# A change to a kernel

A Trainium2 kernel in raw Bass. Each change is traced through the code before it is run; then its result is given, and at the end why.

## The inputs

From the reference program:

~~~python
kernel_name = 'mk_decoder_preln_d1_seqx_r4_06ee3f'
~~~

The reference program's inputs, by name, type and shape:

~~~text
x: float32 [2, 1024, 256]
ctx_1024: float32 [2, 77, 256]
mask_BxS2_ik0: int32 [2, 77]
L0_attn_W_in: float32 [256, 4096]
L0_attn_b_in: float32 [4096]
L0_attn_W_out: float32 [1024, 256]
L0_attn_b_out: float32 [256]
L0_xattn_Wq: float32 [256, 256]
L0_xattn_bq: float32 [256]
L0_xattn_Wk: float32 [256, 256]
L0_xattn_bk: float32 [256]
L0_xattn_Wv: float32 [256, 256]
L0_xattn_bv: float32 [256]
L0_xattn_Wo: float32 [256, 256]
L0_xattn_bo: float32 [256]
L0_ffn_gate_w: float32 [8, 256]
L0_ffn_rms_w: float32 [256]
L0_ffn_W1: float32 [8, 704, 256]
L0_ffn_W2: float32 [8, 704, 256]
L0_ffn_W3: float32 [8, 256, 704]
~~~

## The kernel

This version passes the check below. Parts that the changes do not touch are left out, as marked.

~~~python
from contextlib import ExitStack
import concourse.bass as bass
from concourse import mybir
ALU = mybir.AluOpType
ACT = mybir.ActivationFunctionType
AX = mybir.AxisListType
F32 = mybir.dt.float32
F32R = mybir.dt.float32r
BF16 = mybir.dt.bfloat16
U32 = mybir.dt.uint32
P = 128
B, T, D = 2, 1024, 256
H, DH = 16, 64
DC = D // P
NT = B * T // P
SB = T // P
HALF = T // 2
PAIRS = B * H // 2
QP = H // 2
NB = 2 * SB
NA = (SB - 2)
ROOTS = ((0, 2), (2, 4), (4, 6), (6, 7), (7, 8))
LOGS = ((0, 1), (1, 2), (2, 4), (4, 6), (6, 8))
def parts_until(parts, block):
    return next(i + 1 for i, (_, end) in enumerate(parts) if block < end)
EPS_D, EPS_LN, EPS_RMS = 1e-4, 1e-5, 1e-6
XH, XD = 16, D // 16
KC = 77
HPB = 4
HPC = XH // DC
LOGITS = ((0, 0, 0, 6), (1, 0, 6, 2), (1, 2, 8, 4), (2, 0, 12, 4))
LBANKS = ((0, 0, 6), (1, 6, 6), (2, 12, 4))
E, DE = 8, 704
NC = -(-DE // P)
DEH = DE // 2
ET = 2 * NT + E
NEG = -1e9
C_ID, C_SQ, C_ONES, C_SK, C_ROWS, C_LO, C_HM, C_IOTA, C_UNIT, C_W = 0, 128, 256, 320, 322, 323, 324, 332, 340, 341
R_TRI, R_ONES, R_POS, R_TILE, R_STEP, R_EXCL, R_SIGN, R_TOK = 0, P, 2 * P, 3 * P, 3 * P + ET, 3 * P + ET + NT, 3 * P + ET + NT + 9 * E, 3 * P + ET + NT + 10 * E
R_LANE = R_TOK + NT
R_PAD = R_LANE + 1
R_W = R_PAD + 1
# ... lines 43 to 70 left out
def program(nc, x, ctx_t, mask, w_in, b_in, w_out, w_x, b_cols, rows_in, gate_w, w1, w2, w3, consts, r_consts, out):
    with ExitStack() as ctx:
        def sb(name, shape, dt=F32):
            return ctx.enter_context(nc.sbuf_tensor(name, shape, dt))
        def psum(name, shape, dt=F32):
            return ctx.enter_context(nc.psum_tensor(name, shape, dt))
        def sem(name):
            return ctx.enter_context(nc.semaphore(name))
        ps_s = psum("ps_s", [P, 2, T])
        ps_o = psum("ps_o", [P, T])
        ps_p = psum("ps_p", [P, T])
        h_t = nc.dram_tensor("h_t", [PAIRS, P, T], F32, kind="Internal").ap()
        y_rows = nc.dram_tensor("y_rows", [NT * P + P, D], F32, kind="Internal").ap()
        acc = nc.dram_tensor("acc", [NT * P + P, D], F32, kind="Internal").ap()
# ... lines 85 to 101 left out
        q_hi = sb("q_hi", [P, T], F32R)
        k_hi = sb("k_hi", [P, T], F32R)
# ... lines 104 to 115 left out
        q32, k32, q_sq, v_t = qk, norms, qk_sq, qk_sq
# ... lines 117 to 159 left out
        def take(n):
            room_at[0] += n
            return room[:, room_at[0] - n:room_at[0]]
# ... lines 163 to 224 left out
        S_ = type("Sems", (), s)
        ident = cst[:, C_ID:C_ID + P]
        C_IN, CST_IN = 16 * (DC + 4 + 1 + 4 + 1 + 1), 16 * (1 + 8)
# ... lines 228 to 230 left out
        def _(sp):
            sp.dma_start(x_first[0], x[0].rearrange("(n p) d -> p n d", p=P)).then_inc(S_.x_in, 16)
            sp.dma_start(cst[:], consts).then_inc(S_.cst_in, 16)
            def load_weights(p, q, kind, raw, landed, split):
                if not (isinstance(p, int) and p == 0):
                    sp.wait_ge(S_.x_in, 16)
                    sp.wait_ge(split, 2 * p)
                src = w_in.rearrange("(c p) (q h k n) -> p c q h k n", p=P, h=2, k=2, n=P)
                for c in range(DC):
                    sp.dma_start(raw[:, c], src[:, c, bass.ds(q, 1), :, kind, :].rearrange(
                        "p q h n -> p (q h) n")).then_inc(landed, 16)
            def load_qk(p, q):
                load_weights(p, q, 0, raw_qk, S_.qk_in, S_.wqk_ok)
            def load_vg(p, q):
                load_weights(p, q, 1, raw_vg, S_.vg_in, S_.wvg_ok)
            def store_pair(p):
                sp.wait_ge(S_.x_in, 16)
                sp.wait_ge(S_.h_ok, p + 1)
                sp.dma_start(h_t[bass.ds(p, 1)].rearrange("a p t -> p (a t)"), o_raw[:]).then_inc(S_.h_out, 16)
# ... lines 250 to 288 left out
            for p in range(PAIRS - 4, PAIRS - 1):
                store_pair(p)
            sp.wait_ge(S_.av_blk, SB * (PAIRS - 1) + 4)
            sp.wait_ge(S_.add_ok, NA * (PAIRS - 1) + 2)
            sp.wait_ge(S_.addb_ok, NA * (PAIRS - 1) + 2)
            sp.dma_start(x_sb, x.rearrange("b (n p) d -> p (b n) d", p=P)).then_inc(S_.x2_in, 16)
            sp.wait_ge(S_.av_blk, SB * PAIRS)
            sp.wait_ge(S_.add_ok, NA * PAIRS)
            sp.wait_ge(S_.addb_ok, NA * PAIRS)
            sp.dma_start(rc, r_consts).then_inc(S_.rc_in, 16)
            sp.dma_start(w_o, w_out.rearrange("(q p) n -> p q n", p=P)).then_inc(S_.wo_in, 16)
            def load_tile(i):
                src = h_t.rearrange("(b q) p t -> b p q t", b=B)[bass.ds((i >> 3) & 1, 1), :, :, bass.ds((i & 7) * P, P)]
                sp.dma_start(h_tile, src.rearrange("b p q t -> p (b q) t")).then_inc(S_.ht_in, 16)
            def store_rows(i):
                sp.wait_ge(S_.x_in, 16)
                sp.wait_ge(S_.y_ok, i + 1)
                sp.dma_start(y_rows[bass.ds(i * P, P)], y_n).then_inc(S_.yr_out, 16)
                sp.wait_ge(S_.base_ok, i + 1)
                base_rows = x_sb[:, bass.ds(i, 1), :].rearrange("p a d -> p (a d)")
                sp.dma_start(acc[bass.ds(i * P, P)], base_rows).then_inc(S_.ab_out, 16)
            def load_expert(e, slot):
                for k, w in enumerate((w1, w2)):
                    sp.dma_start(w12[:, slot, k], w[bass.ds(e, 1)].rearrange("e (c p) n -> p (e c) n", p=P)).then_inc(S_.e_in, 16)
                sp.dma_start(w3_sb[:, slot, 0:NC - 1], w3[bass.ds(e, 1), 0:(NC - 1) * P].rearrange(
                    "e (n p) d -> p (e n) d", p=P)).then_inc(S_.e_in, 16)
                sp.dma_start(w3_sb[0:DE - (NC - 1) * P, slot, NC - 1], w3[bass.ds(e, 1), (NC - 1) * P:DE].rearrange(
                    "e p d -> p (e d)")).then_inc(S_.e_in, 16)
# ... lines 317 to 350 left out
        def _(pe):
# ... lines 352 to 378 left out
            def project_step(out, hi, lo, p, k, i):
                th, n, c = i // (3 * DC), i // DC % 3, i % DC
                w, xn_part = ((hi, xn_hi), (lo, xn_hi), (hi, xn_lo))[n]
                tok = ((p >> 3) & 1) * T + th * HALF
                return pe.matmul(out[:, th * HALF:(th + 1) * HALF], w[:, c, k, :], xn_part[:, c, bass.ds(tok, HALF)],
                                 start=n == c == 0, stop=n == 2 and c == DC - 1)
            STEPS = 2 * 3 * DC
            def project_qk(p, i0, i1, rows_before):
                for i in range(i0, i1):
# ... lines 388 to 393 left out
                    if i == STEPS:
                        pe.wait_ge(S_.q_ok, p + 1)
                    mm = project_step(ps_p, wqk_hi, wqk_lo, p, i // STEPS, i % STEPS)
                    if i == STEPS - 1:
# ... lines 398 to 400 left out
            def project_first():
                pe.wait_ge(S_.wqk_ok, 2)
                for k, out in enumerate((ps_p, ps_s[:, 1])):
                    for i in range(STEPS):
                        if k == 0 and i % (STEPS // 2) == 0:
                            pe.wait_ge(S_.xnt_ok, 2 + 2 * (i // (STEPS // 2)))
                        mm = project_step(out, wqk_hi, wqk_lo, 0, k, i)
                    mm.then_inc((S_.q_proj, S_.k_proj)[k], 1)
            def norm_q(n):
                pe.wait_ge(S_.sqq_ok, n + 1)
                if not (isinstance(n, int) and n == 0):
                    pe.wait_ge(S_.max_ok, NB * n - 1)
                for th in range(2):
                    t = slice(th * HALF, (th + 1) * HALF)
                    mm = pe.matmul(ps_s[:, 0, t], cst[:, C_SQ:C_SQ + P], q_sq[:, t], start=True, stop=True)
                mm.then_inc(S_.norm_mm, 1)
            def norm_k(n, out):
                pe.wait_ge(S_.sqk_ok, n + 1)
                if not (isinstance(n, int) and n == 0):
                    pe.wait_ge(S_.qn_ok, n + 1)
                for b in range(SB):
                    mm = pe.matmul(out[:, 2 * b:2 * b + 2], k_sq[:, b * P:(b + 1) * P], cst[:, C_SK:C_SK + 2], start=True, stop=True)
                mm.then_inc(S_.k2_mm, 1)
            def project_v(n, keys):
                pe.wait_ge(S_.wvg_ok, 2 * n + 2)
                if keys is not None:
                    pe.wait_ge(S_.k_cp, keys)
                else:
                    pe.wait_ge(S_.q_ok, 1)
                for i in range(STEPS):
                    mm = project_step(ps_p, wvg_hi, wvg_lo, n, 0, i)
                mm.then_inc(S_.v_proj, 1)
            def project_g(n, out, keys=None):
                if keys is not None:
                    pe.wait_ge(S_.k_cp, keys)
                else:
                    pe.wait_ge(S_.max_ok, NB * n + NB)
                for i in range(STEPS):
                    mm = project_step(out, wvg_hi, wvg_lo, n, 1, i)
                mm.then_inc(S_.g_proj, 1)
            def turn_v(n):
                pe.wait_ge(S_.vt_ok, n + 1)
                if isinstance(n, int) and n == 0:
                    pe.wait_ge(S_.k2_ok, 1)
                else:
                    pe.wait_ge(S_.oraw_ok, n)
                for b in range(SB):
                    mm = pe.transpose(ps_o[:, b * P:(b + 1) * P], v_t[:, b * P:(b + 1) * P], ident)
                mm.then_inc(S_.v_turned, 1)
            def distances(n, b):
# ... lines 451 to 462 left out
                for th in range(2):
                    if fill and b:
                        pe.wait_ge((S_.fill_ok, S_.max_ok)[th], (b, 2 * b)[th])
                    t = slice(th * HALF, (th + 1) * HALF)
                    terms = ((k_hi[:, s_blk], q_hi), (k_hi[:, s_blk], q_lo), (k_lo[:, s_blk], q_hi), (k_n[:], q_n))
                    for i, (k, q) in enumerate(terms):
                        for h in range(2):
# ... lines 470 to 473 left out
                if not fill:
                    mm.then_inc(S_.s_ready, 1)
            def values(n, b):
                if b == 0:
                    pe.wait_ge(S_.v_ok, n + 1)
                if b in [start for start, _ in LOGS]:
                    pe.wait_ge(S_.w_ok, len(LOGS) * n + parts_until(LOGS, b))
                for th in range(2):
                    t = slice(th * HALF, (th + 1) * HALF)
                    for h in range(2):
                        r = slice(h * DH, (h + 1) * DH)
                        mm = pe.matmul(ps_o[r, t], v_pair[:, b, r], wts[:, h, b, t], start=b == 0, stop=b == SB - 1)
                mm.then_inc(S_.av_blk, 1)
            def row_sums(n, turned):
                pe.wait_ge(S_.add_ok, NA * (n + 1))
                pe.wait_ge(S_.addb_ok, NA * (n + 1))
                if turned:
                    pe.wait_ge(S_.vt_ok, n + 2)
                else:
                    pe.wait_ge(S_.rln_ok, n)
                for th in range(2):
                    t = slice(th * HALF, (th + 1) * HALF)
                    for h in range(2):
                        mm = pe.matmul(ps_p[h * DH:(h + 1) * DH, t], cst[:, C_ONES:C_ONES + DH], acc_w[:, h, t], start=True, stop=True)
                mm.then_inc(S_.sum_mm, 1)
            def pair(p, first=False, ahead=2):
                if ahead == 0:
                    context()
                for b in range(SB):
                    values(p, b)
                    if ahead == 2 and b >= 2:
                        project_qk(p + 2, 4 * (b - 2), 4 * (b - 1), None if first else p)
                    if ahead >= 1:
                        distances(p + 1, b)
                if ahead >= 1:
                    if ahead == 1:
                        pe.wait_ge(S_.rln_ok, p)
                    project_v(p + 1, p + 3 if ahead == 2 else PAIRS)
                    if ahead == 2:
                        norm_q(p + 2)
                    project_g(p + 1, ps_s[:, 1])
                    turn_v(p + 1)
                row_sums(p, ahead >= 1)
                if ahead == 2:
                    norm_k(p + 2, ps_s[:, 0])
            pe.wait_ge(S_.cst_in, CST_IN)
# ... lines 520 to 524 left out
            norm_k(0, ps_o)
            for b in range(SB):
                distances(0, b)
                if b == 0:
# ... lines 529 to 539 left out
            norm_k(1, ps_s[:, 0])
            pair(0, first=True)
            with pe.Fori(1, PAIRS - 2) as p:
                pair(p)
            pair(PAIRS - 2, ahead=1)
            pair(PAIRS - 1, ahead=0)
            bank_a, bank_b, bank_x = ps_o[:, 0:512], ps_o[:, 512:1024], ps_s[:, 1, 512:1024]
            def attn_out(i, part, n):
                if part == 0:
                    if n == 0:
                        pe.wait_ge(S_.oraw_ok, PAIRS)
                        pe.wait_ge(S_.wo_in, 16)
                    else:
                        pe.wait_ge(S_.x1_ok, i)
                    pe.wait_ge(S_.ht_in, 16 * (i + 1))
                for q in range(part * H // 4, (part + 1) * H // 4):
                    mm = pe.matmul(bank_a[:, 0:D], h_tile[:, q, :], w_o[:, q, :], start=q == 0, stop=q == H // 2 - 1)
                if part:
                    mm.then_inc(S_.y_mm, 1)
            def turn_x(i, n):
                pe.wait_ge(S_.xn2_ok, i + 1)
                if 1 <= n <= 2:
                    pe.wait_ge(S_.qt_ok, i)
                if n >= 3:
                    pe.wait_ge(S_.gl_ok, i - 2)
                for c in range(DC):
                    mm = pe.transpose(bank_b[:, c * P:(c + 1) * P], xn2[:, c * P:(c + 1) * P], ident)
                mm.then_inc(S_.xt_mm, 1)
            def query(i):
                pe.wait_ge(S_.xnt2_ok, i + 1)
                for c in range(DC):
                    for cc in range(DC):
                        mm = pe.matmul(bank_b[:, c * P:(c + 1) * P], w_x_sb[:, 0, cc, c * P:(c + 1) * P], xn2_t[:, cc, :],
                                       start=cc == 0, stop=cc == DC - 1)
                mm.then_inc(S_.q_mm, 1)
            def logits(i, n):
# ... lines 576 to 581 left out
                for bank, at, h, heads in LOGITS:
                    c, h0 = h // HPC, h % HPC
                    rhs = k_blk[:, bass.ds(((i >> 3) & 1) * DC + c, 1), h0:h0 + heads, :].rearrange("p a h k -> p (a h k)")
                    at = (bank % 2) * HALF + at * KC
                    mm = pe.matmul(ps_s[:, bank // 2, at:at + heads * KC], q_t[:, c, :], rhs, start=True, stop=True)
                mm.then_inc(S_.lg_mm, 1)
            def turn_p(i, k, n):
                if k == 0:
                    pe.wait_ge(S_.exp_ok, i + 1)
                    if n == 0:
                        pe.wait_ge(S_.rln_ok, PAIRS)
                if n >= 1 or k >= 2:
                    pe.wait_ge((S_.pta_ok, S_.ptd_ok)[k % 2], 2 * i + k // 2)
                for j in range(HPB):
                    mm = pe.transpose(ps_p[0:KC, (k % 2) * HALF + j * P:(k % 2) * HALF + (j + 1) * P], lg[:, HPB * k + j, :], ident)
                mm.then_inc(S_.pt_mm, 1)
            def x_values(i, n):
                if n >= 1:
                    pe.wait_ge(S_.x2_ok, i)
                pe.wait_ge(S_.pta_ok, 2 * i + 2)
                pe.wait_ge(S_.ptd_ok, 2 * i + 2)
                for h in range(XH):
                    mm = pe.matmul(bank_x[:, h * (XD + 1):(h + 1) * (XD + 1)], p_t[:, h, :],
                                   v_x[:, bass.ds((i >> 3) & 1, 1), h, :], start=True, stop=True)
                mm.then_inc(S_.avx_mm, 1)
            def turn_o(i):
                pe.wait_ge(S_.o_ok, i + 1)
                for c in range(DC):
                    mm = pe.transpose(bank_x[:, c * P:(c + 1) * P], o_x.rearrange("p h d -> p (h d)")[:, c * P:(c + 1) * P], ident)
                mm.then_inc(S_.ot_mm, 1)
            def x_out(i):
                pe.wait_ge(S_.ot_ok, i + 1)
                for c in range(DC):
                    mm = pe.matmul(bank_x[:, 0:D], o_t[:, c, :], w_x_sb[:, 3, c, :], start=c == 0, stop=c == DC - 1)
                mm.then_inc(S_.out_mm, 1)
            def turn_y(i, queries):
                pe.wait_ge(S_.y_ok, i + 1)
                if queries:
                    pe.wait_ge(S_.qt_ok, i + 3)
                for c in range(DC):
                    mm = pe.transpose(bank_b[:, c * P:(c + 1) * P], y_n[:, c * P:(c + 1) * P], ident)
                mm.then_inc(S_.yt_mm, 1)
            def gates(i):
                pe.wait_ge(S_.yt_ok, i + 1)
                for c in range(DC):
                    mm = pe.matmul(bank_b[:, 0:E], y_tile[:, c, :], gate_sb[:, c, :], start=c == 0, stop=c == DC - 1)
                mm.then_inc(S_.gl_mm, 1)
            def step(t, n, s1=True, s2=True, s3=True, s4=True):
                if s3:
                    turn_p(t - 2, 0, n - 2)
# ... lines 632 to 654 left out
            for t in range(4):
                step(t, t, s2=t >= 1, s3=t >= 2, s4=t >= 3)
            with pe.Fori(4, NT) as t:
                step(t, 4)
            for t in range(NT, NT + 3):
                step(t, 4, s1=False, s2=t <= NT, s3=t <= NT + 1)
            pe.wait_ge(S_.rc_in, 16)
            pe.wait_ge(S_.a_ok, 1)
            pe.wait_ge(S_.l_ok, NT)
            rank = ps_s[:, 0, 0:(NT + 1) * E]
            a_flat = a17.rearrange("p n e -> p (n e)")
            pe.matmul(rank, sums[:, 0:P], a_flat, start=True, stop=True)
            for j in range(1, NT + 1):
                mm = pe.matmul(rank[:, j * E:], sums[:, P:2 * P], a_flat[:, 0:(NT + 1 - j) * E], start=False,
                               stop=True, skip_group_check=True)
            mm.then_inc(S_.rank_mm, 1)
            pe.wait_ge(S_.oh2_ok, 1)
# ... lines 672 to 675 left out
            def turn_in(i, par, k):
                pe.wait_ge((S_.yg_even, S_.yg_odd)[par], 16 * (k + 1))
                if not (isinstance(i, int) and i == 0):
                    pe.wait_ge(S_.ytt_ok, i)
                for c in range(DC):
                    mm = pe.transpose(ps_o[:, c * P:(c + 1) * P], y_in[:, par, c * P:(c + 1) * P], ident)
                mm.then_inc(S_.yt2_mm, 1)
            def up_gate(i, par, j, slot, lead):
                if not lead:
                    pe.wait_ge(S_.hm_ok, 2 * i + j - 1)
                for k in range(2):
                    for c in range(DC):
                        mm = pe.matmul(ps_s[:, k, j * HALF:j * HALF + DEH], y_tt[:, par, c],
                                       w12[:, bass.ds(slot, 1), k, c, j * DEH:(j + 1) * DEH], start=c == 0, stop=c == DC - 1)
                mm.then_inc(S_.ug_mm, 1)
# ... lines 691 to 703 left out
            def down(i, par, slot, lead):
                pe.wait_ge(S_.hta_ok, i + 1)
                pe.wait_ge(S_.htd_ok, i + 1)
                if not lead:
                    pe.wait_ge(S_.o_ok2, i)
                for n in range(NC):
                    m = min(P, DE - n * P)
                    mm = pe.matmul(ps_o[:, HALF:HALF + D], h_tt[0:m, par, n], w3_sb[0:m, bass.ds(slot, 1), n],
                                   start=n == 0, stop=n == NC - 1)
                mm.then_inc(S_.w3_mm, 1)
            def slot_of(i):
                return pe.value_load(tab_i[0:1, bass.ds(ET + i, 1)], min_val=0, max_val=1)
            def expert_tile(i, par, k, n, last=False):
                slot = slot_of(i)
                count = pe.value_load(tab_i[0:1, bass.ds(i, 1)], min_val=64, max_val=64 * E)
# ... lines 719 to 742 left out
            mm.then_inc(S_.wslot_mm, 1)
            with pe.Fori(1, pairs - 1) as k:
                expert_tile(2 * k, 0, k, 2)
                expert_tile(2 * k + 1, 1, k, 2)
            expert_tile(2 * pairs - 2, 0, pairs - 1, 2)
            expert_tile(2 * pairs - 1, 1, pairs - 1, 2, last=True)
            turn_h(2 * pairs - 1, 1, False)
            down(2 * pairs - 1, 1, slot_of(2 * pairs - 1), False)
        @block.vector
        def _(dve):
# ... lines 753 to 758 left out
            def row_stats(b):
                dve.wait_ge((S_.x_in, S_.xb_in)[b], 16)
                for i in range(SB):
                    bn = dve.bn_stats(stats[:, b * SB + i, :], x_first[b][:, i, :])
                bn.then_inc(S_.stats_ok, 1)
            def row_aggr(b):
                dve.wait_ge(S_.stats_ok, b + 1)
                for i in range(b * SB, (b + 1) * SB):
                    bn = dve.bn_aggr(mean_var[:, i, :], stats[:, i, :])
                bn.then_inc(S_.aggr_ok, 1)
            def row_rstd(b):
                dve.wait_ge(S_.std_ok, b + 1)
                dve.reciprocal(rstd[:, b * SB:(b + 1) * SB], std[:, b * SB:(b + 1) * SB]).then_inc(S_.rstd_ok, 1)
            def turned_low(k):
                n, c = k // DC, k % DC
                src = ps_s[:, k // 2, (k % 2) * HALF:(k % 2 + 1) * HALF] if n < 2 else ps_o[:, (k % 2) * HALF:(k % 2 + 1) * HALF]
                dve.wait_ge(S_.xh_ok, k + 1)
                dve.tensor_tensor(xn_lo[:, c, n * HALF:(n + 1) * HALF], src, xn_hi[:, c, n * HALF:(n + 1) * HALF].bitcast(F32),
                                  ALU.subtract).then_inc(S_.xnt_ok, 1)
# ... lines 778 to 780 left out
            dve.wait_ge(S_.rstd_ok, 1)
            for i in range(SB):
                bn = dve.tensor_scalar(xn[0][:, i, :], x_first[0][:, i, :], mean_var[:, i, 0:1], rstd[:, i:i + 1],
                                       ALU.subtract, ALU.mult)
# ... lines 785 to 794 left out
            def bias(k, p):
                return b_pair[:, k, bass.ds(p & (QP - 1), 1)]
            def copy_q(n):
                dve.wait_ge(S_.q_proj, n + 1)
                if not (isinstance(n, int) and n == 0):
                    dve.wait_ge(S_.sqq_ok, n)
                dve.tensor_scalar(q32[:], ps_p[:], bias(0, n), -2.0, ALU.add, ALU.mult).then_inc(S_.q_ok, 1)
            def copy_k(n):
                dve.wait_ge(S_.k_proj, n + 1)
                if not (isinstance(n, int) and n == 0):
                    dve.wait_ge(S_.sqk_ok, n)
                dve.tensor_scalar(k32[:], ps_s[:, 1] if isinstance(n, int) and n == 0 else ps_p[:], bias(1, n), None, ALU.add).then_inc(S_.k_cp, 1)
            def split_high(n):
                dve.wait_ge(S_.q_ok, n + 1)
                dve.wait_ge(S_.k_cp, n + 1)
                dve.tensor_copy(q_hi[:], q32[:])
                dve.tensor_copy(k_hi[:], k32[:]).then_inc(S_.hi_ok, 1)
            def split_low(n):
                dve.wait_ge(S_.hi_ok, n + 1)
                dve.tensor_tensor(q_lo[:], q32[:], q_hi[:].bitcast(F32), ALU.subtract)
                dve.tensor_tensor(k_lo[:], k32[:], k_hi[:].bitcast(F32), ALU.subtract).then_inc(S_.split_ok, 1)
            def norm_rows(n):
                dve.wait_ge(S_.norm_mm, n + 1)
                dve.tensor_copy(q_n[:], ps_s[:, 0]).then_inc(S_.qn1, 1)
                dve.wait_ge(S_.qn1, n + 1)
                dve.scalar_tensor_tensor(out=q_n[:], in0=q_n[:].bitcast(F32), scalar=cst[:, C_LO:C_LO + 1], in1=ps_s[:, 0],
                                         op0=ALU.mult, op1=ALU.add).then_inc(S_.qn_ok, 1)
            def copy_k2(n):
                dve.wait_ge(S_.k2_mm, n + 1)
                dve.tensor_copy(k2[:], ps_o[:, 0:NB] if isinstance(n, int) and n == 0 else ps_s[:, 0, 0:NB]).then_inc(S_.k2_ok, 1)
            def copy_vt(n, normed):
                dve.wait_ge(S_.v_proj, n + 1)
                dve.wait_ge(S_.norm_mm, normed)
                dve.tensor_scalar(v_t[:], ps_p[:], bias(2, n), None, ALU.add).then_inc(S_.vt_ok, 1)
            def copy_g(n):
                dve.wait_ge(S_.g_proj, n + 1)
                g = vg[:, bass.ds(n & 1, 1)].rearrange("p a t -> p (a t)")
                dve.tensor_scalar(g, ps_p[:] if isinstance(n, int) and n == 0 else ps_s[:, 1], bias(3, n), None, ALU.add).then_inc(S_.g_ok, 1)
            def copy_v(n):
                dve.wait_ge(S_.v_turned, n + 1)
                dve.tensor_copy(v_pair.rearrange("p b d -> p (b d)"), ps_o[:]).then_inc(S_.v_ok, 1)
            def copy_values(n):
                dve.wait_ge(S_.av_blk, SB * (n + 1))
                if not (isinstance(n, int) and n == 0):
                    dve.wait_ge(S_.h_out, 16 * n)
                dve.tensor_copy(o_raw[:], ps_o[:]).then_inc(S_.oraw_ok, 1)
            def add_first(n):
                dve.wait_ge(S_.w_ok, len(LOGS) * n + parts_until(LOGS, 1))
                if not (isinstance(n, int) and n == 0):
                    dve.wait_ge(S_.sum_mm, n)
                for h in range(2):
                    dve.tensor_tensor(acc_w[:, h], wts[:, h, 0], wts[:, h, 1], ALU.add).then_inc(S_.add0_ok, 1)
            def add_second(n, b):
                dve.wait_ge(S_.w_ok, len(LOGS) * n + parts_until(LOGS, b))
                if b == 2:
                    dve.wait_ge(S_.add0_ok, 2 * n + 2)
                else:
                    dve.wait_ge(S_.addb_ok, NA * n + b - 2)
                dve.tensor_tensor(acc_w[:, 1], acc_w[:, 1], wts[:, 1, b], ALU.add).then_inc(S_.addb_ok, 1)
            def guard(n, b, free):
                if not (isinstance(n, int) and n == 0) and b <= 1:
                    dve.wait_ge(S_.add0_ok, 2 * n)
                if free is not None:
                    dve.wait_ge(S_.addb_ok, free)
                dve.wait_ge(S_.s_ready, SB * (n - 1) + b + 1)
                if free is not None:
                    dve.wait_ge(S_.add_ok, free)
                for h in range(2):
                    dve.tensor_scalar(wts[:, h, b, :], ps_s[:, h, :], k2[:, 2 * b + h:2 * b + h + 1], 0.0,
                                      ALU.add, ALU.max).then_inc(S_.max_ok, 1)
            def guard_halves(b):
                for th in range(2):
                    t = slice(th * HALF, (th + 1) * HALF)
                    dve.wait_ge(S_.fill_s, 2 * b + th + 1)
                    for h in range(2):
                        g = dve.tensor_scalar(wts[:, h, b, t], ps_s[:, h, t], k2[:, 2 * b + h:2 * b + h + 1], 0.0, ALU.add, ALU.max)
                        if th:
                            g.then_inc(S_.max_ok, 1)
                        elif h:
                            g.then_inc(S_.fill_ok, 1)
            def gate(n):
                dve.wait_ge(S_.gr_ok, n + 1)
                dve.wait_ge(S_.oraw_ok, n + 1)
                g = vg[:, bass.ds(n & 1, 1)].rearrange("p a t -> p (a t)")
                dve.tensor_tensor(o_raw[:], o_raw[:], g, ALU.mult).then_inc(S_.h_ok, 1)
            def context():
                dve.wait_ge(S_.c_in, C_IN)
                dve.tensor_scalar(mask_f[:].rearrange("p b k -> p (b k)"), mask_i[:], NEG, None, ALU.mult)
                dve.wait_ge(S_.kv_mm, 1)
                for b in range(B):
                    for c in range(DC):
                        kk = dve.tensor_scalar(k_raw[:, b * DC + c], ps_s[:, 0, (b * DC + c) * KC:(b * DC + c + 1) * KC],
                                               b_qk_x[:, DC + c:DC + c + 1], None, ALU.add)
                kk.then_inc(S_.k_ok, 1)
                dve.wait_ge(S_.k_ok, 1)
                for bc in range(B * DC):
                    dve.tensor_tensor(k_blk[:, bc], k_raw[:, bc].unsqueeze(1).broadcast_to([P, HPC, KC]),
                                      cst[:, C_HM:C_HM + HPC].unsqueeze(2).broadcast_to([P, HPC, KC]), ALU.mult)
                for b in range(B):
                    vv = dve.tensor_tensor(v_x[:, b, :, 0:XD], ps_s[0:KC, 0, HALF + b * D:HALF + (b + 1) * D].rearrange("p (h d) -> p h d", d=XD),
                                           brow[0:KC, 1].rearrange("p (h d) -> p h d", d=XD), ALU.add)
                vv.then_inc(S_.kv_ok, 1)
            def pair(p, first=False, ahead=2):
                if ahead >= 1:
                    dve.wait_ge(S_.k2_ok, p + 2)
                add_first(p)
                if ahead == 0:
                    context()
                for b in range(SB):
                    if b == 6 and not first:
                        gate(p - 1)
                    if b == 4 and ahead == 2:
                        copy_q(p + 2)
                    if b == 7 and ahead == 2:
                        copy_k(p + 2)
                    if b >= 2:
                        add_second(p, b)
                    if ahead >= 1:
                        guard(p + 1, b, NA * p + (b - 1) if b >= 2 else None)
                copy_values(p)
                if ahead == 2:
                    split_high(p + 2)
                if ahead >= 1:
                    copy_vt(p + 1, p + 3 if ahead == 2 else PAIRS)
                if ahead == 2:
                    norm_rows(p + 2)
                if ahead >= 1:
                    copy_g(p + 1)
                    copy_v(p + 1)
                if ahead == 2:
                    split_low(p + 2)
                    copy_k2(p + 2)
            row_stats(1)
            copy_q(0)
            row_aggr(1)
            copy_k(0)
            row_rstd(1)
            split_low(0)
            norm_rows(0)
            copy_k2(0)
            copy_vt(0, 1)
            for b in range(SB):
                if b == 4:
                    dve.wait_ge(S_.zero_out, 32)
                guard_halves(b)
                if b == 0:
                    copy_v(0)
                if b == 3:
                    copy_q(1)
                    turned_low(4)
                    turned_low(5)
                if b == 4:
                    turned_low(6)
                    turned_low(7)
            copy_k(1)
            split_high(1)
            norm_rows(1)
            copy_g(0)
            split_low(1)
            copy_k2(1)
            pair(0, first=True)
            with dve.Fori(1, PAIRS - 2) as p:
                pair(p)
            pair(PAIRS - 2, ahead=1)
            pair(PAIRS - 1, ahead=0)
            dve.wait_ge(S_.x2_in, 16)
            dve.tensor_tensor(x_sb, x_sb, brow[:, 0:1].broadcast_to([P, NT, D]), ALU.add).then_inc(S_.xb_ok, 1)
            bank_a, bank_b, bank_x = ps_o[:, 0:512], ps_o[:, 512:1024], ps_s[:, 1, 512:1024]
            def xt(i):
                return x_sb[:, bass.ds(i, 1), :].rearrange("p a d -> p (a d)")
# ... lines 965 to 978 left out
            def norm_x(i, n):
                dve.wait_ge(S_.r1_ok, i + 1)
                dve.wait_ge(S_.mv_ok, i + 1)
                if n >= 1:
                    dve.wait_ge(S_.xt_mm, i)
                dve.tensor_scalar(xn2, x1s, mv2[:, 0, 0:1], r2[:, 0:1], ALU.subtract, ALU.mult).then_inc(S_.xn2_ok, 1)
            def copy_xt(i):
                dve.wait_ge(S_.xt_mm, i + 1)
                dve.tensor_copy(xn2_t.rearrange("p c t -> p (c t)"), bank_b[:, 0:D]).then_inc(S_.xnt2_ok, 1)
            def copy_xq(i):
                dve.wait_ge(S_.q_mm, i + 1)
                for c in range(DC):
                    q = dve.tensor_scalar(q_t[:, c], bank_b[:, c * P:(c + 1) * P], b_qk_x[:, c:c + 1], XD ** -0.5, ALU.add, ALU.mult)
                q.then_inc(S_.qt_ok, 1)
# ... lines 993 to 1007 left out
            def probs_t(i, k, n):
                dve.wait_ge(S_.pt_mm, 4 * i + k + 1)
                if n >= 1:
                    dve.wait_ge(S_.avx_mm, i)
                dve.tensor_copy(p_t[:, HPB * k:HPB * (k + 1), :].rearrange("p h t -> p (h t)"),
                                ps_p[0:KC, HALF:2 * HALF]).then_inc(S_.ptd_ok, 1)
            def divide(i):
                dve.wait_ge(S_.avx_mm, i + 1)
                av = bank_x[:, 0:XH * (XD + 1)].rearrange("p (h d) -> p h d", d=XD + 1)
                dve.reciprocal(den[:], av[:, :, XD]).then_inc(S_.den_ok, 1)
                dve.wait_ge(S_.den_ok, i + 1)
                dve.tensor_tensor(o_x, av[:, :, 0:XD], den[:].unsqueeze(2).broadcast_to([P, XH, XD]), ALU.mult).then_inc(S_.o_ok, 1)
            def copy_o(i):
                dve.wait_ge(S_.ot_mm, i + 1)
                dve.tensor_copy(o_t.rearrange("p c t -> p (c t)"), bank_x[:, 0:D]).then_inc(S_.ot_ok, 1)
            def residual2(i, n):
                dve.wait_ge(S_.out_mm, i + 1)
                if n >= 1:
                    dve.wait_ge(S_.base_ok, i)
                dve.wait_ge(S_.x1b_ok, i + 1)
                dve.tensor_tensor(x2s, xt(i), bank_x[:, 0:D], ALU.add).then_inc(S_.x2_ok, 1)
                dve.wait_ge(S_.x2_ok, i + 1)
                dve.bn_stats(st2[:, 1, :], x2s).then_inc(S_.st2_ok, 1)
            def moments2(i):
                dve.wait_ge(S_.xb_ok, 1)
                dve.wait_ge(S_.st2_ok, i + 1)
                dve.bn_aggr(mv2[:, 1, :], st2[:, 1, :]).then_inc(S_.mv2_ok, 1)
            def norm_x2(i, n):
                dve.wait_ge(S_.r2_ok, i + 1)
                if n >= 1:
                    dve.wait_ge(S_.base_ok, i)
                dve.tensor_scalar(xin, x2s, mv2[:, 1, 0:1], r2[:, 1:2], ALU.subtract, ALU.mult).then_inc(S_.xin_ok, 1)
            def expert_in(i, n):
                dve.wait_ge(S_.r3_ok, i + 1)
                if n >= 1:
                    dve.wait_ge(S_.yr_out, 16 * i)
                dve.scalar_tensor_tensor(out=y_n, in0=xin, scalar=r2[:, 2:3], in1=brow[:, 3], op0=ALU.mult,
                                         op1=ALU.mult).then_inc(S_.y_ok, 1)
            def copy_y(i):
                dve.wait_ge(S_.yt_mm, i + 1)
                dve.tensor_copy(y_tile.rearrange("p c t -> p (c t)"), bank_b[:, 0:D]).then_inc(S_.yt_ok, 1)
            def copy_gates(i):
                dve.wait_ge(S_.gl_mm, i + 1)
                dve.tensor_copy(gl[:, bass.ds(i, 1), :].rearrange("p a e -> p (a e)"), bank_b[:, 0:E]).then_inc(S_.gl_ok, 1)
            def step(t, n, s1=True, s2=True, s3=True, s4=True):
                if s3:
                    probs_t(t - 2, 1, n - 2)
# ... lines 1055 to 1082 left out
            for t in range(4):
                step(t, t, s2=t >= 1, s3=t >= 2, s4=t >= 3)
                if t == 0:
                    gate(PAIRS - 1)
                    dve.wait_ge(S_.h_ok, PAIRS)
            with dve.Fori(4, NT) as t:
                step(t, 4)
            for t in range(NT, NT + 3):
                step(t, 4, s1=False, s2=t <= NT, s3=t <= NT + 1)
            dve.wait_ge(S_.gl_ok, NT)
            for i in range(NT):
# ... lines 1094 to 1204 left out
            def read_slot_weights():
                part = ps_o[:, 256:256 + 3 * ET].rearrange("p (j e) -> p j e", j=3)
                dve.wait_ge(S_.wslot_mm, 1)
                dve.tensor_copy(w_slot[:], part[:, 0]).then_inc(S_.wslot_ok, 1)
                for j in (1, 2):
                    dve.wait_ge(S_.wslot_ok, j)
                    dve.tensor_tensor(w_slot[:], w_slot[:], part[:, j], ALU.add).then_inc(S_.wslot_ok, 1)
            def copy_in(i, par, n):
                dve.wait_ge(S_.yt2_mm, i + 1)
                if n >= 2:
                    dve.wait_ge(S_.ug_mm, 2 * i - 2)
                dve.tensor_copy(y_tt[:, par].rearrange("p c t -> p (c t)"), ps_o[:, 0:D]).then_inc(S_.ytt_ok, 1)
            def gated(i, par, j, n):
                dve.wait_ge(S_.silu_ok, 2 * i + j + 1)
                if j == 0 and n >= 2:
                    dve.wait_ge(S_.th_b, i - 1)
                t = slice(j * DEH, (j + 1) * DEH)
                dve.tensor_tensor(h_sb[:, par, t], s_up[:, t], ps_s[:, 1, j * HALF:j * HALF + DEH], ALU.mult).then_inc(S_.hm_ok, 1)
            def copy_h(i, par, n):
                dve.wait_ge(S_.th_b, i + 1)
                if n >= 2:
                    dve.wait_ge(S_.w3_mm, i - 1)
                m = DE - (NC - 1) * P
                dve.tensor_copy(h_tt[:, par, 4], ps_p[:, 4 * P:5 * P])
                dve.tensor_copy(h_tt[0:m, par, 5], ps_p[0:m, 5 * P:6 * P]).then_inc(S_.htd_ok, 1)
            def expert_tile(i, par, n, last=False):
                gated(i, par, 0, n)
                if n >= 1:
                    copy_h(i - 1, 1 - par, n - 1)
                gated(i, par, 1, n)
                if not last:
                    copy_in(i + 1, 1 - par, n + 1)
            weigh_slots(0)
            copy_in(0, 0, 0)
            expert_tile(0, 0, 0)
            weigh_slots(1)
            expert_tile(1, 1, 1)
            read_slot_weights()
            expert_tile(2, 0, 2)
            expert_tile(3, 1, 3)
            dve.wait_ge(S_.tab_ok, 1)
            pairs = dve.value_load(pairs_i[0:1, 0:1], min_val=NT - 2, max_val=ET // 2 - 2) + 2
            with dve.Fori(2, pairs - 1) as k:
                expert_tile(2 * k, 0, 3)
                expert_tile(2 * k + 1, 1, 3)
            expert_tile(2 * pairs - 2, 0, 3)
            expert_tile(2 * pairs - 1, 1, 3, last=True)
            copy_h(2 * pairs - 1, 1, 3)
        @block.scalar
        def _(act):
            act.wait_ge(S_.eps_ok, 1)
            def row_std(b):
                act.wait_ge(S_.aggr_ok, b + 1)
                act.activation(std[:, b * SB:(b + 1) * SB], mean_var[:, b * SB:(b + 1) * SB, 1], ACT.Sqrt,
                               bias=eps_ln[:, 0:1]).then_inc(S_.std_ok, 1)
            def turned_high(k):
                n, c = k // DC, k % DC
                src = ps_s[:, k // 2, (k % 2) * HALF:(k % 2 + 1) * HALF] if n < 2 else ps_o[:, (k % 2) * HALF:(k % 2 + 1) * HALF]
                act.wait_ge(S_.tr_ok, k + 1)
                act.activation(xn_hi[:, c, n * HALF:(n + 1) * HALF], src, ACT.Copy).then_inc(S_.xh_ok, 1)
            act.preload_act_table_set("sqrt_and_others")
            row_std(0)
            for k in range(4):
                turned_high(k)
            act.wait_ge(S_.q_ok, 1)
            act.activation(q_hi[:], q32[:], ACT.Copy)
            row_std(1)
            act.wait_ge(S_.k_cp, 1)
            act.activation(k_hi[:], k32[:], ACT.Copy).then_inc(S_.hi_ok, 1)
            def chunk(start, end):
                return wts[:, :, start:end, :].rearrange("p h b t -> p h (b t)")
            def rows(n):
                act.wait_ge(S_.sum_mm, n + 1)
                if not (isinstance(n, int) and n == 0):
                    act.wait_ge(S_.gr_ok, n)
                act.activation(rinv[:], ps_p[:], ACT.Ln, bias=eps_d[:, 0:1]).then_inc(S_.rln_ok, 1)
                act.wait_ge(S_.rln_ok, n + 1)
                act.activation(rinv[:], rinv[:], ACT.Exp, scale=-1.0).then_inc(S_.r_ok, 1)
            def roots(n):
                for start, end in ROOTS:
                    if isinstance(n, int) and start in (2, 4):
                        turned_high(start + 2)
                        turned_high(start + 3)
                    act.wait_ge(S_.max_ok, NB * n + 2 * end)
                    act.activation(chunk(start, end), chunk(start, end), ACT.Sqrt).then_inc(S_.sqrt_ok, 1)
            def weights(n, first):
                act.preload_act_table_set("natural_log_exp_and_others")
                for c, (start, end) in enumerate(LOGS):
                    act.wait_ge(S_.sqrt_ok, len(ROOTS) * n + parts_until(ROOTS, end - 1))
                    act.activation(chunk(start, end), chunk(start, end), ACT.Ln, bias=eps_d[:, 0:1]).then_inc(S_.ln_ok, 1)
                    act.wait_ge(S_.ln_ok, len(LOGS) * n + c + 1)
                    act.activation(chunk(start, end), chunk(start, end), ACT.Exp, scale=-2.0).then_inc(S_.w_ok, 1)
                    if c == 2 and not first:
                        rows(n - 1)
            roots(0)
            weights(0, True)
            with act.Fori(1, PAIRS) as p:
                roots(p)
                weights(p, False)
            rows(PAIRS - 1)
            def probs_t(i, k, n):
                act.wait_ge(S_.pt_mm, 4 * i + k + 1)
                if n >= 1:
                    act.wait_ge(S_.avx_mm, i)
                act.activation(p_t[:, HPB * k:HPB * (k + 1), :].rearrange("p h t -> p (h t)"), ps_p[0:KC, 0:HALF],
                               ACT.Copy).then_inc(S_.pta_ok, 1)
            def rstd_of(i, src, dst, scale, eps, logged, ready):
                act.activation(dst, src, ACT.Ln, bias=eps[:, 0:1], scale=scale).then_inc(logged, 1)
                act.wait_ge(logged, i + 1)
                act.activation(dst, dst, ACT.Exp, scale=-0.5).then_inc(ready, 1)
            def step(t, n, s1=True, s2=True, s3=True, s4=True):
                if s3:
                    probs_t(t - 2, 0, n - 2)
                if s4:
                    i = t - 3
                    act.wait_ge(S_.mv2_ok, i + 1)
                    if n >= 4:
                        act.wait_ge(S_.xin_ok, i)
                    rstd_of(i, mv2[:, 1, 1:2], r2[:, 1:2], 1.0, eps_ln, S_.lr2, S_.r2_ok)
                if s3:
                    probs_t(t - 2, 2, n - 2)
                if s4:
                    act.wait_ge(S_.xin_ok, i + 1)
                    if n >= 4:
                        act.wait_ge(S_.y_ok, i)
                    act.activation(sq_junk, xin, ACT.Square, accum_out=r2[:, 3:4]).then_inc(S_.ms_ok, 1)
                    act.wait_ge(S_.ms_ok, i + 1)
                    rstd_of(i, r2[:, 3:4], r2[:, 2:3], 1.0 / D, eps_rms, S_.lr3, S_.r3_ok)
                if s2:
                    act.wait_ge(S_.sub_ok, t)
                    act.activation(lg, lg, ACT.Exp).then_inc(S_.exp_ok, 1)
                if s1:
                    act.wait_ge(S_.mv_ok, t + 1)
                    if n >= 1:
                        act.wait_ge(S_.xn2_ok, t)
                    rstd_of(t, mv2[:, 0, 1:2], r2[:, 0:1], 1.0, eps_ln, S_.lr1, S_.r1_ok)
            for t in range(4):
                step(t, t, s2=t >= 1, s3=t >= 2, s4=t >= 3)
            with act.Fori(4, NT) as t:
                step(t, 4)
            for t in range(NT, NT + 3):
                step(t, 4, s1=False, s2=t <= NT, s3=t <= NT + 1)
            act.wait_ge(S_.dlt_ok, 1)
            act.activation(pw[:, 1], pw[:, 0], ACT.Exp).then_inc(S_.pe_ok, 1)
            def silu(i, j, n):
                act.wait_ge(S_.ug_mm, 2 * i + j + 1)
                if n >= 1:
                    act.wait_ge(S_.hm_ok, 2 * i + j - 1)
                act.activation(s_up[:, j * DEH:(j + 1) * DEH], ps_s[:, 0, j * HALF:j * HALF + DEH],
                               ACT.Silu).then_inc(S_.silu_ok, 1)
            def copy_h(i, par, n):
                act.wait_ge(S_.th_a, i + 1)
                if n >= 2:
                    act.wait_ge(S_.w3_mm, i - 1)
                act.activation(h_tt[:, par, 0:4].rearrange("p n t -> p (n t)"), ps_p[:, 0:4 * P], ACT.Copy).then_inc(S_.hta_ok, 1)
            def copy_out(i, par, k, n):
                act.wait_ge(S_.w3_mm, i + 1)
                if n >= 2:
                    act.wait_ge((S_.os_even, S_.os_odd)[par], 16 * k)
                act.wait_ge(S_.wslot_ok, 3)
                act.activation(o_sb[:, par], ps_o[:, HALF:HALF + D], ACT.Copy, scale=w_slot[:, bass.ds(i, 1)]).then_inc(S_.o_ok2, 1)
            def expert_tile(i, par, k, n):
                silu(i, 0, n)
                if n >= 1:
                    copy_h(i - 1, 1 - par, n - 1)
                silu(i, 1, n)
                if n >= 1:
                    copy_out(i - 1, 1 - par, k if par else k - 1, n - 1)
# ... lines 1373 to 1377 left out
            pairs = act.value_load(pairs_i[0:1, 0:1], min_val=NT - 2, max_val=ET // 2 - 2) + 2
            with act.Fori(2, pairs) as k:
                expert_tile(2 * k, 0, k, 3)
                expert_tile(2 * k + 1, 1, k, 3)
# ... lines 1382 to 1384 left out
        def _(pool):
            unit = cst[:, C_UNIT:C_UNIT + 1].broadcast_to([P, T])
            def split_w(n, raw, hi, lo, landed, done, projected, width):
                pool.wait_ge(landed, 16 * DC * (n + 1))
                if not (isinstance(n, int) and n == 0):
                    pool.wait_ge(projected, n)
                out_hi, out_lo = (w[:].rearrange("p c k (h d) -> p c h k d", d=DH) for w in (hi, lo))
# ... lines 1392 to 1400 left out
            def split_qk(n):
                split_w(n, raw_qk, wqk_hi, wqk_lo, S_.qk_in, S_.wqk_ok, S_.k_proj, 0)
            def split_vg(n):
                split_w(n, raw_vg, wvg_hi, wvg_lo, S_.vg_in, S_.wvg_ok, S_.g_proj, 0)
            def square_q(n, turned):
                pool.wait_ge(S_.q_ok, n + 1)
                if turned is not None:
                    pool.wait_ge(S_.v_turned, turned)
                pool.tensor_tensor(q_sq[:], q32[:], q32[:], ALU.mult).then_inc(S_.sqq_ok, 1)
            def square_k(n):
                pool.wait_ge(S_.k_cp, n + 1)
                if not (isinstance(n, int) and n == 0):
                    pool.wait_ge(S_.k2_mm, n)
                pool.tensor_tensor(k_sq[:], k32[:], k32[:], ALU.mult).then_inc(S_.sqk_ok, 1)
            def add_block(n, b):
                pool.wait_ge(S_.w_ok, len(LOGS) * n + parts_until(LOGS, b))
                if b == 2:
                    pool.wait_ge(S_.add0_ok, 2 * n + 1)
                else:
                    pool.wait_ge(S_.add_ok, NA * n + b - 2)
                pool.tensor_tensor(acc_w[:, 0], acc_w[:, 0], wts[:, 0, b], ALU.add).then_inc(S_.add_ok, 1)
            def gate_rows(n):
                pool.wait_ge(S_.r_ok, n + 1)
                g = vg[:, bass.ds(n & 1, 1)].rearrange("p a t -> p (a t)")
                pool.wait_ge(S_.g_ok, n + 1)
                pool.tensor_tensor(g, g, rinv[:], ALU.mult).then_inc(S_.gr_ok, 1)
            def pair(p, first=False, ahead=2, later=3):
                for b in range(2, SB):
                    if b == 4 and not first:
                        gate_rows(p - 1)
                    add_block(p, b)
                if ahead == 2:
                    square_q(p + 2, p + 1)
                    square_k(p + 2)
                    if later == 3:
                        split_qk(p + 3)
                    split_vg(p + 2)
# ... lines 1438 to 1443 left out
            pool.wait_ge(S_.rstd_ok, 2)
            for i in range(SB):
                bn = pool.tensor_scalar(xn[1][:, i, :], x_first[1][:, i, :], mean_var[:, SB + i, 0:1], rstd[:, SB + i:SB + i + 1],
                                        ALU.subtract, ALU.mult)
            bn.then_inc(S_.xnb_ok, 1)
# ... lines 1449 to 1451 left out
            split_vg(1)
            pair(0, first=True)
            with pool.Fori(1, PAIRS - 3) as p:
                pair(p)
            pair(PAIRS - 3, later=2)
            pair(PAIRS - 2, ahead=1)
            pair(PAIRS - 1, ahead=0)
            gate_rows(PAIRS - 1)
            pool.wait_ge(S_.gr_ok, PAIRS)
            pool.wait_ge(S_.c_in, C_IN)
            def step(t, s1=True, s2=True, s4=True):
                if s4:
                    i = t - 3
# ... lines 1465 to 1474 left out
            for t in range(4):
                step(t, s2=t >= 1, s4=t >= 3)
            with pool.Fori(4, NT) as t:
                step(t)
            for t in range(NT, NT + 3):
                step(t, s1=False, s2=t <= NT)
            def fetch(k, par, n):
                i = 2 * k + par
# ... lines 1483 to 1491 left out
                pool.indirect_dma_start(out=y_in[:, par], out_offset=None, in_=y_rows,
                                        in_offset=bass.IndirectOffsetOnAxis(ap=tok_now[:, par:par + 1], axis=0)).then_inc(q, 16)
            def put(k, par, first=False):
                i = 2 * k + par
                now = S_.put_first if first else (S_.put_even, S_.put_odd)[par]
# ... lines 1497 to 1516 left out
            for par in range(2):
                fetch(1, par, 1)
            put(0, 0, True)
            fetch(2, 0, 1)
            put(0, 1, True)
            fetch(2, 1, 1)
            put(1, 0)
            with pool.Fori(3, pairs) as k:
                fetch(k, 0, 1)
                put(k - 2, 1)
# ... lines 1527 to 1531 left out
def kernel(x, ctx_1024, mask_BxS2_ik0, L0_attn_W_in, L0_attn_b_in, L0_attn_W_out, L0_attn_b_out,
           L0_xattn_Wq, L0_xattn_bq, L0_xattn_Wk, L0_xattn_bk, L0_xattn_Wv, L0_xattn_bv, L0_xattn_Wo, L0_xattn_bo,
           L0_ffn_gate_w, L0_ffn_rms_w, L0_ffn_W1, L0_ffn_W2, L0_ffn_W3):
    import numpy as np
    import concourse.bacc as bacc
    from concourse.bass_utils import run_bass_kernel_spmd
    a = np.asarray
# ... lines 1539 to 1554 left out
    }
    nc = bacc.Bacc("TRN2", target_bir_lowering=False, num_devices=1)
    laid_out = {n: np.ascontiguousarray(v) for n, v in laid_out.items()}
    args = [nc.dram_tensor(f"in_{n}", v.shape, mybir.dt.from_np(v.dtype), kind="ExternalInput").ap() for n, v in laid_out.items()]
    out = nc.dram_tensor("out_y", (B, T, D), F32, kind="ExternalOutput").ap()
# ... lines 1560 to 1563 left out
~~~

## The check

Each version is built for the chip and then run in the instruction-level simulator with its race detector on. The run must end, and the outputs must be finite and agree with the reference within bounds. A version can fail by a data race, a semaphore race, a deadlock, NaN or inf, wrong values, a read of memory that it has not written, or a refusal by the build. The simulator fills memory that was never written with NaN and refuses most reads of bytes that still belong to an earlier tile. The race detector takes semaphore waits and drains, with what follows from them, as order. Queue order serves between TensorE's matmuls and transposes, except in the row-tile case below; on another engine it does not order a compute instruction's write after an earlier compute instruction's read, whatever the distance. It also counts as data races, when nothing orders them, two engines on one PSUM bank and 32-partition quadrant, reads included; two matmuls from different row tiles of one tiling mode into one bank and quadrant; and two Pool instructions in which different Q7 cores both read or both write the same 16 partitions, the cores being counted from each operand's start partition. A wait on an engine's compute instruction covers its earlier compute instructions. Most reads of SBUF or PSUM bytes last written under another tensor's name are refused, padding included.

## Change 1, to the kernel above

~~~diff
--- before.py
+++ after.py
@@ -912,8 +912,6 @@
                     if ahead >= 1:
                         guard(p + 1, b, NA * p + (b - 1) if b >= 2 else None)
                 copy_values(p)
-                if ahead == 2:
-                    split_high(p + 2)
                 if ahead >= 1:
                     copy_vt(p + 1, p + 3 if ahead == 2 else PAIRS)
                 if ahead == 2:
@@ -1280,8 +1278,16 @@
                 act.activation(rinv[:], ps_p[:], ACT.Ln, bias=eps_d[:, 0:1]).then_inc(S_.rln_ok, 1)
                 act.wait_ge(S_.rln_ok, n + 1)
                 act.activation(rinv[:], rinv[:], ACT.Exp, scale=-1.0).then_inc(S_.r_ok, 1)
-            def roots(n):
+            def split_high(n):
+                act.wait_ge(S_.q_ok, n + 1)
+                act.wait_ge(S_.s_ready, SB * (n - 1))
+                act.activation(q_hi[:], q32[:], ACT.Copy)
+                act.wait_ge(S_.k_cp, n + 1)
+                act.activation(k_hi[:], k32[:], ACT.Copy).then_inc(S_.hi_ok, 1)
+            def roots(n, ahead=False):
                 for start, end in ROOTS:
+                    if ahead and end == SB:
+                        split_high(n + 1)
                     if isinstance(n, int) and start in (2, 4):
                         turned_high(start + 2)
                         turned_high(start + 3)
@@ -1298,9 +1304,11 @@
                         rows(n - 1)
             roots(0)
             weights(0, True)
-            with act.Fori(1, PAIRS) as p:
-                roots(p)
+            with act.Fori(1, PAIRS - 1) as p:
+                roots(p, ahead=True)
                 weights(p, False)
+            roots(PAIRS - 1)
+            weights(PAIRS - 1, False)
             rows(PAIRS - 1)
             def probs_t(i, k, n):
                 act.wait_ge(S_.pt_mm, 4 * i + k + 1)
~~~

### Trace

1. Hunks in order.
   - DVE `pair`: removes `split_high(p + 2)` between `copy_values(p)` and `copy_vt(p + 1, ...)`. Touches `q_hi`, `k_hi`, `q32`, `k32`, `hi_ok`, and the DVE waits on `q_ok` and `k_cp`.
   - ACT: adds `split_high(n)` with waits on `q_ok`, `s_ready` and `k_cp`, two Copy activations, and an increment of `hi_ok`. `roots` gains `ahead` and calls `split_high(n + 1)` before the part with `end == SB`.
   - ACT loop: `Fori(1, PAIRS)` becomes `Fori(1, PAIRS - 1)` with `roots(p, ahead=True)`. Pair `PAIRS - 1` is peeled into `roots(PAIRS - 1)` and `weights(PAIRS - 1, False)`, called with a Python int.

2. Counts. `PAIRS = B * H // 2` = 16. The DVE called `split_high(p + 2)` for p = 0..13, so for pairs 2..15. ACT calls `split_high(n + 1)` for n = 1..14, again pairs 2..15. `hi_ok` goes to 1 (ACT startup), 2 (DVE `split_high(1)`), 3 (ACT, n = 1), ..., 16 (ACT, n = 14). `split_low(15)` waits for 16. The totals match.

3. Could two engines incrementing `hi_ok` be a semaphore race? ACT's third increment follows `act.wait_ge(S_.q_ok, 3)`. The DVE reaches that `q_ok` in `copy_q(2)`, inside `pair(0)`, after its own `split_high(1)`. Hence 2 always precedes 3. The startup increment to 1 precedes the DVE's, through `split_low(0)`, which waits `hi_ok >= 1`.

4. May ACT overwrite `q_hi`/`k_hi` while PE still reads the previous pair's? For n = 1 the call is `split_high(2)`, waiting `s_ready >= 8 * 1`. `guard(n, b)` waits `SB * (n - 1) + b + 1`, so 8 is the increment of `distances(1, 7)`. For n = 14 the wait is 112, from `distances(14, 7)`. Matmuls complete in order, so all of that pair's reads are finished. The DVE's `split_low(n)` also reads `q_hi`; ACT has already waited `max_ok >= 16n + 14` for part (6, 7), incremented by later DVE guards, and that wait covers earlier DVE instructions. Ordered.

5. Is `q32` or `k32` overwritten under ACT's reads? `copy_q(n + 2)` and `copy_k(n + 2)` come after `split_low(n + 1)` on the DVE, which waits `hi_ok >= n + 2`, the increment on the `k_hi` activation. That covers the earlier `q_hi` activation too.

6. Removed DVE waits: `q_ok >= p + 3` and `k_cp >= p + 3`. They ordered `split_low`'s reads after the copies. Now `split_low(p + 2)` waits on `hi_ok`, and ACT incremented that only after both waits, so the order carries through. `norm_rows` waits `norm_mm`, and `copy_vt` has its own `v_proj` and `norm_mm` waits.

7. Can ACT block everyone? In `roots(n)` with n = p + 1, ACT stops for `k_cp >= n + 2` before part (7, 8). The DVE does `copy_k(p + 2)` at b = 7, before `guard(n, 7)`. That needs `k_proj`, issued by PE at b = 7 before `distances(n, 7)`; PE's `values(p, 7)` needs `w_ok` of pair p, which ACT completed in its previous `weights`. `add_block(p, ...)` and `add_second(p, ...)` need the same finished weights. `distances(n, 7)` does not depend on ACT's root of block 7 by any printed line (lines 451 to 462 are left out). No cycle among printed lines.

8. Operands: a Copy activation from F32 SBUF into F32R SBUF is the form startup already uses (`act.activation(q_hi[:], q32[:], ACT.Copy)`). Legal for the engine. The wait value `SB * (n - 1)` in a loop is an expression of the loop register, of the kind `guard` uses.

9. The peeled call. What in `roots` depends on n being an int? The body has
   `if isinstance(n, int) and start in (2, 4):`
   `    turned_high(start + 2)`
   `    turned_high(start + 3)`.
   Before the change only `roots(0)` passed an int; n = 15 came in as a loop register, so this branch was skipped. Now `roots(15)` passes the Python int 15, and the test has no `n == 0`. So at start = 2 ACT emits `turned_high(4)` and `turned_high(5)`, and at start = 4 `turned_high(6)` and `turned_high(7)`.

10. What does `turned_high(4)` do there? k = 4, `DC` = 2, so n = 2, c = 0. `src` is `ps_o[:, 0:512]`, since n is not below 2. The wait is `tr_ok >= 5`, and startup already met it, since `roots(0)` waited for the same value. It then reads one full `ps_o` bank and writes `xn_hi[:, 0, 1024:1536]`. k = 5 reads `ps_o[:, 512:1024]` into `xn_hi[:, 1, 1024:1536]`; k = 6 and 7 read the two banks again into columns 1536:2048.

11. Is anything using `ps_o` then? Just before, ACT waited `max_ok >= 16 * 15 + 4` for part (0, 2): `guard(15, 1)` is done, so `distances(15, 1)` is done and PE is past `values(14, 1)`. The next PE work in `pair(14, ahead=1)` is `values(14, 2)` .. `values(14, 7)`, each with
   `pe.matmul(ps_o[r, t], v_pair[:, b, r], wts[:, h, b, t], start=b == 0, stop=b == SB - 1)`
   for both halves and both head rows, hence both banks and all four quadrants. Their waits are on `w_ok` of pair 14, reached in ACT's `weights(14)` before `roots(15)`. Does any of them wait on `turned_high`? Its only increment is `xh_ok`, whose printed waiter is the DVE's `turned_low`, at startup. Does ACT wait for them? Only `tr_ok >= 5`, stale. Nothing orders ACT's read of `ps_o` with PE's later writes of the same banks and quadrants. The Trainium skill's page "PSUM — Partial Sum Buffer" says TensorE writing and ScalarE reading one bank and quadrant together is a collision, whatever the columns.

12. Could later `max_ok` waits order it after the fact? The DVE and PE go on with `guard(15, 2)` and `values(14, 3)` without ACT's root; `guard` waits `addb_ok`, `s_ready` and `add_ok`, fed by weights of pair 14. So the unordered pair stands at start = 2 on every schedule. At start = 4 the wait is `max_ok >= 248`, leaving `values(14, 4)` to `values(14, 7)` unordered with k = 6, 7.

13. Second place: `xn_hi`. Pair 15 belongs to batch 1 (`(15 >> 3) & 1` = 1), so `project_v(15)` and `project_g(15)` read `xn_part[:, c, 1024...]`. PE reaches them after `distances(15, 7)` without waiting on ACT's new writes: another race, and V and gate projections from partial attention sums would be wrong values as well.

14. Ranking. The moved `split_high` holds. The peeled `roots(15)` re-emits the startup transposes' copies: the `ps_o` conflict with `values(14, b)` is met first, before the overwritten `xn_hi` can affect an output. Nothing in it hangs or looks illegal to a build. The forecast is a data race.

Verdict before the run: it fails with a data race (chance of passing: 3 in 100).

### Result

The version failed with a data race.

~~~text
PsumBankConflict: PSUM bank conflict (core 0): Activation READ(ps_o) and the earlier PE WRITE(ps_o) both use PSUM bank 4, partitions 0-31, and nothing orders them: the earlier instruction is PE instruction #3581 and engine Activation is only synchronized with PE instructions through #3520.
Prior Instruction I-1515 :  PE Matmult out=[dt.float32@ps_o_set:[[1024, 64], [1, 512]]] in=[dt.float32@wts_set+5120:[[16384, 128], [1, 512]], dt.float32@g_r_set+640:[[1024, 128], [1, 64]]] start_tensor_calc=False stop_tensor_calc=False tile_size=(128, 64) tile_position=(0, 0) 
Current Instruction I-4677 : ACT Activation wait:S[tr_ok]>=5 out=[dt.float32r@xn_hi_set+1024:[[4096, 128], [1, 512]]] in=[dt.float32@ps_o_set:[[1024, 128], [1, 512]], 0, 1, 0] func=ActivationFunctionType.Copy  update:S[xh_ok]++1
~~~

## Trying a fix

Steps 9 to 11 found this: I-4677, waiting `tr_ok` >= 5, is `turned_high(4)` re-emitted by `roots(PAIRS - 1)`, against the `ps_o` matmul I-1515 in bank 4. The branch must be confined to pair 0; that also removes the `xn_hi` writes of step 13.

~~~diff
--- before.py
+++ after.py
@@ -1289,5 +1289,5 @@
                     if ahead and end == SB:
                         split_high(n + 1)
-                    if isinstance(n, int) and start in (2, 4):
+                    if isinstance(n, int) and n == 0 and start in (2, 4):
                         turned_high(start + 2)
                         turned_high(start + 3)
~~~

With `n == 0` in the test, only `roots(0)` emits the four startup copies, so both the `ps_o` and the `xn_hi` conflicts go. The peeled `weights(PAIRS - 1, False)` has no similar int branch, since `rows` tests for zero. The moved `split_high` runs for pairs 2 to 15, and `hi_ok` ends at 16. Left-out waits in `distances` and other users of `qk` and `norms` remain the risk, a small one. Chance of passing: 90 in 100.

The patched version passed the check.

The run confirms that `n == 0` removes the race and that the moved `split_high` passes with it, on the simulator only, since the patched version was not run on a chip. The patch cures the fault: `roots(PAIRS - 1)` no longer issues the four copies, no order is added, and nothing of the change is given up. The forecast's doubt about left-out waits is settled for this check only.

## Why change 1 failed

Two engines may not use one PSUM bank and quadrant unordered: that rule comes from the message and the Trainium skill's "PSUM — Partial Sum Buffer". Before the change, pair 15 ran in `act.Fori(1, PAIRS)`, where `p` is no int, so only `roots(0)` took the branch.

A chip could be harmed: the accesses can collide, and even without a collision `project_v(15)` and `project_g(15)` can read overwritten `xn_hi`, by the code (not run).

The trace in hindsight. The forecast of a data race was right, and by the real cause. Steps 9 to 11 decided it: the peeled call passes an int, the test has no `n == 0`, and the message shows the wait, source and destination of step 10. The block-5 matmul lies within the `values(14, 2)` .. `values(14, 7)` of step 11. Recounted, `max_ok` 244 and 248, `hi_ok` 16, and `s_ready` 8 and 112 hold. Step 7 leaned in part on left-out lines of `distances`; the patched version, which keeps the moved `split_high`, passed, so that doubt is settled for the check; steps 3 to 6 raised none, and the same run bears them out. The second fault, of step 13, was not reported by itself; the same condition removes its writes.

To carry over. When an iteration is peeled out of a hardware loop and called with a Python int, check every `isinstance(n, int)` test in the called helpers, above all one that lacks `n == 0`, for startup work that would be issued again.
